# A change to a kernel

A Trainium2 kernel in raw Bass. Each change is traced through the code before it is run; then its result is given, and at the end why.

## The inputs

The reference program's inputs, by name, type and shape:

~~~text
x: float32 [8, 128, 256]
ctx_2048: float32 [8, 128, 256]
g_xattn: float32 [1]
g_ffn: float32 [1]
L0_xattn_ssm_kernel: float32 [16, 256]
L0_xattn_D: float32 [16]
L0_ffn_w_gate_up: float32 [2048, 256]
L0_ffn_w_proj: float32 [256, 1024]
~~~

## The kernel

This version passes the check below. Parts that the changes do not touch are left out, as marked.

~~~python
from contextlib import ExitStack
import concourse.bass as bass
from concourse import mybir
ALU = mybir.AluOpType
ACT = mybir.ActivationFunctionType
AX = mybir.AxisListType
F32 = mybir.dt.float32
F16 = mybir.dt.float16
BF16 = mybir.dt.bfloat16
RMAX = bass.bass_isa.ReduceOp.max
P = 128
B, D_MODEL, L = 8, 128, 256
H, HD = 16, 8
HID = 1024
LN_EPS = 1e-5
RMS_EPS = 2.0 ** -23
NB = 4
LB = L // P
UNITS = H * LB * NB
HU = LB * NB
WRAP = 12
PAIRS = 36
ROWS_A, ROWS_B = 5, 3
WIDE = 16
HG = 4
MB = HID // P
W_ORDER = (0, 2, 1, 3)
R = HID // P
GROUP = 64
CW = 512
CHUNKS = 2 * HID // CW
TOK = NB * P
def flamingo_layer(nc, x, ctx_in, g_xattn, g_ffn, w_turned, d_skip, w_gu, w_proj, out):
    ctx = ExitStack()
    with ctx:
        def sb(name, shape, dt):
            return ctx.enter_context(nc.sbuf_tensor(name, shape, dt))
        def sem(name):
            return ctx.enter_context(nc.semaphore(name))
        def view(buf, offset, *dims):
            row = 1
            for n in buf.shape[1:]:
                row *= n
            return bass.AP(tensor=buf, offset=offset, ap=[[row, P], *[list(d) for d in dims]])
        x_nat = sb("x_nat", [P, B, L], F32)
        c_nat = sb("c_nat", [P, B, L], F32)
        x1 = c_nat
        n_nat = sb("n_nat", [P, B, L], F32)
        toep = sb("toep", [P, H, L], F32)
        k_t = [sb(f"k_t{i}", [P, UNITS * WRAP], F32) for i in range(2)]
        q_t = [sb(f"q_t{i}", [P, UNITS * WRAP], F32) for i in range(2)]
        kv = [sb(f"kv{i}", [P, UNITS * PAIRS], F32) for i in range(2)]
        prod_a = sb("prod_a", [P, HU, ROWS_A, H * HD], F32)
        prod_b = sb("prod_b", [P, 2 * HG * HU * ROWS_B * WIDE], F32)
        fold_b = sb("fold_b", [P, HG * HU * WIDE], F32)
        sum_b = sb("sum_b", [P, HU, H * HD], F32)
        w_nat = sb("w_nat", [P, 2, R, L], BF16)
        wp_nat = sb("wp_nat", [P, LB, HID], BF16)
        wq = sb("wq", [P, LB, 2 * HID], BF16)
        wpq = sb("wpq", [P, R, L], BF16)
        w_abs = sb("w_abs", [P, CHUNKS, LB * CW], BF16)
        w_sgn = sb("w_sgn", [P, CHUNKS, LB * CW], BF16)
        w_scale = sb("w_scale", [P, CHUNKS, LB * CW], BF16)
        w_half = sb("w_half", [P, LB * CW], BF16)
        w_val = sb("w_val", [P, LB * CW], BF16)
        wp_abs = sb("wp_abs", [P, R, L], BF16)
        wp_sgn = sb("wp_sgn", [P, R, L], BF16)
        wp_scale = sb("wp_scale", [P, L], BF16)
# ... lines 69 to 71 left out
        anti = sb("anti", [P, P], F32)
        ones_col = sb("ones_col", [P, 2], F32)
        ones64 = sb("ones64", [P, P], BF16)
        ones8 = sb("ones8", [P, P], BF16)
        pick = sb("pick", [P, 2], BF16)
        d_row = sb("d_row", [P, H], F32)
        g_raw = sb("g_raw", [P, 2], F32)
        g_tanh = sb("g_tanh", [P, 2], F32)
# ... lines 80 to 83 left out
        minus_half = sb("minus_half", [P, NB], F32)
        s_max = sb("s_max", [P, 4], F32)
        h_scale = sb("h_scale", [P, 4], F32)
# ... lines 87 to 112 stand in the diff
        norm_ready = sem("norm_ready")
        tp_written = sem("tp_written")
        tp_read = sem("tp_read")
        k_ready = [sem(f"k_ready{i}") for i in range(2)]
        q_ready = [sem(f"q_ready{i}") for i in range(2)]
        kv_ready = [sem(f"kv_ready{i}") for i in range(2)]
        kv_first = sem("kv_first")
        y_ready = sem("y_ready")
        y_used = sem("y_used")
        sumb_ready = sem("sumb_ready")
        sum_ready = sem("sum_ready")
        scale_ready = sem("scale_ready")
        clip_ready = sem("clip_ready")
        wq_ready = sem("wq_ready")
        wpq_ready = sem("wpq_ready")
        smax_psum = sem("smax_psum")
        smax_col = sem("smax_col")
        smax_all = sem("smax_all")
        hscale_ready = sem("hscale_ready")
        tanh_ready = sem("tanh_ready")
# ... lines 133 to 136 left out
        xlo_ready = sem("xlo_ready")
# ... lines 138 to 141 left out
        hhi_ready = sem("hhi_ready")
        hsq_ready = sem("hsq_ready")
        hacc_ready = sem("hacc_ready")
        hlo_ready = [sem(f"hlo_ready{i}") for i in range(2)]
        o_ready = sem("o_ready")
        ssq_ready = sem("ssq_ready")
        ms_ready = sem("ms_ready")
        coef_ready = sem("coef_ready")
# ... lines 150 to 160 stand in the diff
            eng.tensor_tensor(view(kv[i], o0, (PAIRS, n), (HD, 4), (1, HD)),
                              view(k_t[i], k0, (WRAP, n), (0, 4), (1, HD)),
                              view(k_t[i], k0, (WRAP, n), (1, 4), (1, HD)), ALU.mult)
# ... lines 164 to 176 stand in the diff
        def _(sp):
            def halves(t, i):
                return t[NB * i:NB * (i + 1)].rearrange("b p l -> p b l")
# ... lines 180 to 193 stand in the diff
            sp.wait_ge(stored, 16 * B)
        @block.gpsimd
        def _(pool):
            steps = [0]
            def link(ins):
                steps[0] += 1
                ins.then_inc(pool_step, 1)
                pool.wait_ge(pool_step, steps[0])
            def inv_sqrt(k, n):
                pool.wait_ge(var_ready, n + 1)
# ... lines 204 to 211 stand in the diff
            def sum_rows_b(i, g):
                n = H // HG * i + g
                pool.wait_ge(y_used, HG * (n + 1))
                if i == 1 and g == 0:
                    pool.wait_ge(red_ready, NB)
                units = HG * HU
                row = [view(prod_b, n % 2 * units * ROWS_B * WIDE + r * WIDE, (ROWS_B * WIDE, units), (1, HD + 3))
                       for r in range(ROWS_B)]
                if n >= 1:
                    pool.wait_ge(sumb_ready, n)
                total = view(fold_b, 0, (WIDE, units), (1, HD + 3))
                link(nc.gpsimd.tensor_tensor(total, row[0], row[1], ALU.add))
                link(nc.gpsimd.tensor_tensor(total, total, row[2], ALU.add))
                nc.gpsimd.tensor_tensor(view(sum_b, HG * HD * g, (HD, HG), (H * HD, HU), (1, HD)),
                                        view(fold_b, 0, (HU * WIDE, HG), (WIDE, HU), (1, HD)),
                                        view(fold_b, HD, (HU * WIDE, HG), (WIDE, HU), (1, HD)),
                                        ALU.add).then_inc(sumb_ready, 1)
            def add_squares(i, m):
                n = MB * i + m
                pool.wait_ge(hsq_ready, n + 1)
                if i == 1 and m == 1:
# ... lines 233 to 240 stand in the diff
                    pool.wait_ge(tanh_ready, 1)
                c = slice(NB * i, NB * (i + 1))
                link(nc.gpsimd.tensor_tensor(ms_r[:, c], ms[:, c], minus_half[:], ALU.pow))
                nc.gpsimd.tensor_tensor(coef[:, c], ms_r[:, c], view(g_tanh, 1, (0, NB)), ALU.mult)\
                    .then_inc(coef_ready, 1)
            link(nc.gpsimd.memset(ident[:], 0.0))
            nc.gpsimd.affine_select(out=ident[:], in_=ident[:], compare_op=ALU.not_equal, fill=1.0, base=0,
                                    pattern=[[-1, P]], channel_multiplier=1).then_inc(ident_ready, 1)
# ... lines 249 to 271 stand in the diff
                                         pattern=[[-per, P // per], [0, per]], channel_multiplier=1))
# ... lines 273 to 311 stand in the diff
                    act.wait_ge(tp_written, use + n + 1)
                    for lb in range(LB):
                        ins = nc.scalar.copy(
                            view(dst, lb * NB * WRAP + 2 * n * WRAP, (WRAP, 2), (HU * WRAP, H), (1, HD)),
                            view(ps, (TP + n) * 512 + lb * 256, (P, 2), (HD, H), (1, HD)))
                    ins.then_inc(tp_read, 1)
                act.wait_ge(tp_read, use + 2)
                nc.scalar.copy(view(dst, HD, (WRAP, UNITS), (1, 4)),
                               view(dst, 0, (WRAP, UNITS), (1, 4))).then_inc(ready, 1)
            def evac_w(use, a, s):
                act.wait_ge(tp_written, use + 1)
                bank = ps[:, TP + use % 2, :].bitcast(BF16)
                nc.scalar.activation(a, bank, ACT.Abs)
                nc.scalar.activation(s, bank, ACT.Sign).then_inc(tp_read, 1)
            def evac_scale(k):
                act.wait_ge(sum_ready, k + 1)
                bank = GU + 2 * (k % 2)
# ... lines 329 to 345 stand in the diff
            act.wait_ge(sum_ready, CHUNKS + 1)
            nc.scalar.mul(wp_scale[:], ps[:, TP, 0:L], 1.0 / GROUP).then_inc(scale_ready, 1)
# ... lines 348 to 354 stand in the diff
                act.wait_ge(gate_ready, n + 1)
                if n >= 2:
                    act.wait_ge(h_ready, n - 1)
                nc.scalar.activation(silu[:, n % 2, :], ps[:, GU + 2 * (n % 2), :], ACT.Silu).then_inc(silu_ready, 1)
            def parts_of_h(i, m):
                n = MB * i + m
# ... lines 361 to 372 stand in the diff
                    if m < MB:
                        gate_silu(i, m)
# ... lines 375 to 377 left out
        def _(dve):
            steps = [0]
            def link(ins):
                steps[0] += 1
                ins.then_inc(dve_step, 1)
                dve.wait_ge(dve_step, steps[0])
            def norm_stats(src, k, i, bs):
                for b in bs:
                    last = nc.vector.bn_stats(stats[:, NB * k + b, :], src[:, NB * i + b, :])
                link(last)
                for b in bs:
                    last = nc.vector.bn_aggr(mv[:, NB * k + b, :], stats[:, NB * k + b, :])
                link(last)
                c = slice(NB * k + bs[0], NB * k + bs[-1] + 1)
                nc.vector.tensor_scalar(var_eps[:, c], mv[:, c, 1], LN_EPS, None, ALU.add).then_inc(var_ready, 1)
            def normalise(src, k, i, bs, turned):
                for b in bs:
                    o = (NB * i + b) * L
                    dst = view(n_nat, o + P - 1, (P, LB), (-1, P)) if turned else view(n_nat, o, (P, LB), (1, P))
                    nc.vector.tensor_scalar(dst, view(src, o, (P, LB), (1, P)), mv[:, NB * k + b, 0:1],
                                            rstd[:, NB * k + b:NB * k + b + 1],
                                            ALU.subtract, ALU.mult).then_inc(norm_ready, 1)
            def products(i, h):
# ... lines 401 to 404 left out
                if n >= 2 * HG and h % HG == 0:
                    dve.wait_ge(sumb_ready, n // HG - 1)
# ... lines 407 to 414 left out
                nc.vector.tensor_tensor(view(prod_b, b0 + 1, (ROWS_B * WIDE, HU), (WIDE + 1, ROWS_B), (1, HD)),
                                        view(ps, y0 + HD, (PAIRS, HU), (HD, ROWS_B), (1, HD)),
                                        view(q_t[i], q0, (WRAP, HU), (0, ROWS_B), (1, HD)),
                                        ALU.mult).then_inc(y_used, 1)
            def clip(k):
                s = w_scale[:, W_ORDER[k], :]
                dve.wait_ge(scale_ready, k + 1)
                nc.vector.tensor_scalar(s, s, 1e-8, None, ALU.max).then_inc(clip_ready, 1)
            def ternary(a, sgn, s, half, val, dst, done):
                nc.vector.tensor_scalar(half, s, 0.5, None, ALU.mult)
                link(nc.vector.tensor_tensor(val, s, a, ALU.subtract))
                link(nc.vector.tensor_tensor(val, a, val, ALU.add))
# ... lines 427 to 440 stand in the diff
                link(nc.vector.tensor_scalar(wp_half[:], wp_scale[:], 0.5, None, ALU.mult))
                s, half = view(wp_scale, 0, (0, R), (1, L)), view(wp_half, 0, (0, R), (1, L))
                link(nc.vector.tensor_tensor(wpq[:], s, wp_abs[:], ALU.subtract))
                link(nc.vector.tensor_tensor(wpq[:], wp_abs[:], wpq[:], ALU.add))
                link(nc.vector.tensor_tensor(wp_abs[:], wp_abs[:], half, ALU.is_gt))
                link(nc.vector.tensor_tensor(wpq[:], wpq[:], wp_abs[:], ALU.mult))
                nc.vector.tensor_tensor(wpq[:], wpq[:], wp_sgn[:], ALU.mult).then_inc(wpq_ready, 1)
            def hidden_scale():
                dve.wait_ge(smax_psum, 1)
                nc.vector.tensor_reduce(s_max[:, 0:1], ps[:, TP + 1, 0:2 * LB * 2 * HID // P], AX.X, ALU.max)\
                    .then_inc(smax_col, 1)
            def hidden_scale_2():
                dve.wait_ge(smax_all, 1)
                link(nc.vector.reciprocal(s_max[:, 2:3], s_max[:, 1:2]))
                link(nc.vector.scalar_tensor_tensor(h_scale[:, 0:1], s_max[:, 2:3], 0.5, s_max[:, 2:3],
                                                    ALU.mult, ALU.mult))
                link(nc.vector.scalar_tensor_tensor(h_scale[:, 1:2], h_scale[:, 0:1], RMS_EPS, h_scale[:, 0:1],
                                                    ALU.mult, ALU.mult))
            def residual(i, b):
                if i == 0 and b == 0:
                    dve.wait_ge(tanh_ready, 1)
                dve.wait_ge(red_ready, NB * i + b + 1)
                o = (NB * i + b) * L
# ... lines 464 to 470 stand in the diff
                        residual(i, b)
                    dve.wait_ge(x1_ready, NB * i + bs[-1] + 1)
                    norm_stats(x1, 2 + i, i, bs)
# ... lines 474 to 513 stand in the diff
                g0 = GROUP * n
                nc.vector.memset(ones64[g0:g0 + GROUP, g0:g0 + GROUP], 1.0)
                nc.vector.memset(pick[g0:g0 + 1, n:n + 1], 1.0).then_inc(sel_ready, 1)
            dve.wait_ge(ident_ready, 1)
            nc.vector.tensor_copy(ident_b[:], ident[:]).then_inc(sel_ready, 1)
# ... lines 519 to 569 stand in the diff
                result(1, b)
        @block.tensor
        def _(pe):
            def transpose(dst, src, start=True, stop=True):
                eye = ident if src.dtype == F32 else ident_b
                return nc.tensor.matmul(dst, src, eye[:], start=start, stop=stop, is_transpose=True,
                                        skip_group_check=True)
            def tp_bank(use):
                if use >= 2:
                    pe.wait_ge(tp_read, use - 1)
                return TP + use % 2
            def heads(src, i, use):
                for n in range(2):
                    bank = tp_bank(use + n)
                    for lb in range(LB):
                        for b in range(2):
                            last = transpose(ps[:, bank, 256 * lb + P * b:256 * lb + P * (b + 1)],
                                             src[:, NB * i + 2 * n + b, P * lb:P * (lb + 1)])
                    last.then_inc(tp_written, 1)
# ... lines 589 to 591 left out
            def q_heads(i):
                pe.wait_ge(norm_ready, NB * (i + 1))
                heads(n_nat, i, USE_Q[i])
            def conv(i, h):
                n = H * i + h
                if i == 0 and h % HG == 0:
# ... lines 598 to 607 stand in the diff
                bank = YB + n % 2
                nc.tensor.matmul(ps[:, bank, 0:2 * w], toep[:, h, P:2 * P], kv[i][:, o:o + 2 * w], start=True, stop=False)
                nc.tensor.matmul(ps[:, bank, w:2 * w], toep[:, h, 0:P], kv[i][:, o:o + w],
                                 start=False, stop=True).then_inc(y_ready, 1)
            def w_transposes(c):
                half, r0 = c * CW // HID, (c * CW % HID) // P
                if c % 2 == 0:
                    pe.wait_ge(ld_w[half], 16)
                bank = ps[:, tp_bank(USE_W[c]), :].bitcast(BF16)
                for n in range(LB):
                    for r in range(CW // P):
                        o = CW * n + P * r
                        last = transpose(bank[:, o:o + P], w_nat[:, half, r0 + r, P * n:P * (n + 1)])
                last.then_inc(tp_written, 1)
            def group_sums(k):
                c = W_ORDER[k]
                pe.wait_ge(tp_read, USE_W[c] + 1)
                if k >= 2:
                    pe.wait_ge(scale_ready, k - 1)
                bank = GU + 2 * (k % 2)
                for n in range(LB):
                    last = nc.tensor.matmul(ps[:, bank + n, :], ones64[:], w_abs[:, c, CW * n:CW * (n + 1)],
                                            start=True, stop=True)
                last.then_inc(sum_ready, 1)
            def wp_transposes():
                pe.wait_ge(ld_w[2], 16)
                for n in range(2):
                    bank = ps[:, tp_bank(USE_WP + n), :].bitcast(BF16)
                    for r in range(R // 2 * n, R // 2 * (n + 1)):
                        for d in range(LB):
                            o = L * (r % (R // 2)) + P * d
                            last = transpose(bank[:, o:o + P], wp_nat[:, d, r::R])
                    last.then_inc(tp_written, 1)
            def wp_sums():
                pe.wait_ge(consts_ready, 1)
                pe.wait_ge(tp_read, N_USES)
                pe.wait_ge(scale_ready, CHUNKS)
                for r in range(R):
                    last = nc.tensor.matmul(ps[:, TP, 0:L], ones8[:], wp_abs[:, r, :], start=(r == 0), stop=(r == R - 1))
                last.then_inc(sum_ready, 1)
            def pick_scales():
                pe.wait_ge(clip_ready, CHUNKS)
                for c in range(CHUNKS):
                    for r in range(LB * CW // P):
                        o = 2 * (LB * CW // P * c + r)
                        last = nc.tensor.matmul(ps[:, TP + 1, o:o + 2], w_scale[:, c, P * r:P * (r + 1)],
                                                pick[:], start=True, stop=True)
                last.then_inc(smax_psum, 1)
            def reduce_rows(i, second):
                if second:
                    pe.wait_ge(sumb_ready, H // HG * (i + 1))
                else:
                    pe.wait_ge(y_used, H * (i + 1))
                    if i == 0:
                        pe.wait_ge(scale_ready, CHUNKS)
                    else:
                        pe.wait_ge(h_ready, MB)
                for b in range(NB):
                    for lb in range(LB):
                        u = lb * NB + b
                        dst = ps[:, GU + b, P * lb:P * (lb + 1)]
                        if second:
                            last = transpose(dst, sum_b[:, u, :], False, lb == LB - 1)
                        else:
                            for r in range(ROWS_A):
                                transpose(dst, prod_a[:, u, r, :], lb == 0 and r == 0, False)
# ... lines 674 to 689 stand in the diff
                n = MB * i + m
                bank = GU + 2 * (n % 2)
# ... lines 692 to 700 stand in the diff
                    for d in range(LB):
                        for part in range(2):
                            last = nc.tensor.matmul(ps[:, bank + half, :],
                                                    wq[:, d, HID * half + P * m:HID * half + P * (m + 1)],
                                                    xt[i][:, part, d, :],
                                                    start=(d == 0 and part == 0), stop=(d == 1 and part == 1))
# ... lines 707 to 717 stand in the diff
                    if b == 0:
                        pe.wait_ge(hhi_ready, MB * i + m + 1)
                    for part in range(2):
                        if b == 0 and part == 1:
                            pe.wait_ge(hlo_ready[i], m + 1)
                        last = nc.tensor.matmul(ps[:, bank, 0:L], (h_hi, h_lo)[part][:, m, t], wpq[:, m, :],
                                                start=(m == 0 and part == 0), stop=(m == MB - 1 and part == 1))
# ... lines 725 to 788 stand in the diff
    from concourse.bass_utils import run_bass_kernel_spmd
    nc = bacc.Bacc("TRN2", target_bir_lowering=False, num_devices=1)
    turned = np.zeros((H, P + L), np.float32)
    turned[:, :L] = np.asarray(L0_xattn_ssm_kernel)[:, ::-1]
# ... lines 793 to 802 left out
~~~

## The check

Each version is built for the chip and then run in the instruction-level simulator with its race detector on. The run must end, and the outputs must be finite and agree with the reference within bounds. A version can fail by a data race, a semaphore race, a deadlock, NaN or inf, wrong values, a read of memory that it has not written, or a refusal by the build. The simulator fills memory that was never written with NaN and refuses most reads of bytes that still belong to an earlier tile. The race detector takes semaphore waits and drains, with what follows from them, as order. Queue order serves between TensorE's matmuls and transposes, except in the row-tile case below; on another engine it does not order a compute instruction's write after an earlier compute instruction's read, whatever the distance. It also counts as data races, when nothing orders them, two engines on one PSUM bank and 32-partition quadrant, reads included; two matmuls from different row tiles of one tiling mode into one bank and quadrant; and two Pool instructions in which different Q7 cores both read or both write the same 16 partitions, the cores being counted from each operand's start partition. A wait on an engine's compute instruction covers its earlier compute instructions. Most reads of SBUF or PSUM bytes last written under another tensor's name are refused, padding included.

## Change 1, to the kernel above

~~~diff
--- before.py
+++ after.py
@@ -87,26 +87,30 @@
         ms = sb("ms", [P, 2 * NB], F32)
         ms_r = sb("ms_r", [P, 2 * NB], F32)
         coef = sb("coef", [P, 2 * NB], F32)
-        h_val = sb("h_val", [P, 2, TOK], F32)
+        h_free = sb("h_free", [P, 2, TOK], F32)
         d_eye = kv[1][:, 0:H * P].rearrange("p (h m) -> p h m", h=H)
         xt = [k_t[i][:, 0:1024].bitcast(F16).rearrange("p (s d t) -> p s d t", s=2, d=LB) for i in range(2)]
         h_hi = kv[0][:, 0:2048].bitcast(F16).rearrange("p (m t) -> p m t", m=MB)
         h_lo = kv[0][:, 2048:4096].bitcast(F16).rearrange("p (m t) -> p m t", m=MB)
         silu = w_nat[:, 0].rearrange("p r l -> p (r l)").bitcast(F32).rearrange("p (n t) -> p n t", n=2)
-        h_sq = w_nat[:, 1].rearrange("p r l -> p (r l)").bitcast(F32).rearrange("p (n t) -> p n t", n=2)
+        h_sq = [q_t[0][:, TOK * n:TOK * (n + 1)] for n in range(3)] + [k_t[1][:, 2 * TOK:3 * TOK]]
+        h_val = [h_free[:, 0, :], h_free[:, 1, :], k_t[0][:, 2 * TOK:3 * TOK]]
         h_acc = wp_nat[:, 0, :].bitcast(F32)
         ps = ctx.enter_context(nc.psum_tensor("ps", [P, 8, 512], F32))
-        TP, YB, GU = 0, 2, 4
+        TP, YB, GU, XT = 0, 2, 4, 6
+        OUT = (TP, TP + 1, YB, YB + 1)
         ld_ctx = [sem(f"ld_ctx{i}") for i in range(2)]
         ld_x = [sem(f"ld_x{i}") for i in range(2)]
         ld_t = [sem(f"ld_t{g}") for g in range(H // HG)]
-        ld_small = sem("ld_small")
+        ld_d = sem("ld_d")
+        ld_g = sem("ld_g")
         ld_w = [sem(f"ld_w{n}") for n in range(3)]
         ident_ready = sem("ident_ready")
         consts_ready = sem("consts_ready")
         sel_ready = sem("sel_ready")
         pool_step = sem("pool_step")
         dve_step = sem("dve_step")
+        deye_ready = sem("deye_ready")
         diag_ready = sem("diag_ready")
         var_ready = sem("var_ready")
         rstd_ready = sem("rstd_ready")
@@ -150,11 +154,12 @@
         y_out = sem("y_out")
         stored = sem("stored")
         USE_K = (0, 6)
-        USE_Q = (2, 8)
-        USE_W = {0: 4, 2: 5, 1: 10, 3: 11}
+        USE_Q = (2, 10)
+        USE_W = {0: 4, 2: 5, 1: 8, 3: 9}
         USE_WP = 12
         N_USES = USE_WP + 2
         ADDS = MB - 1
+        Q_STEPS = (1, 1, 1, 2)
         def pair_products(eng, i, g):
             n = HG * HU
             k0, o0 = g * n * WRAP, g * n * PAIRS
@@ -164,13 +169,13 @@
             eng.tensor_tensor(view(kv[i], o0 + 4 * HD, (PAIRS, n), (1, 4)),
                               view(k_t[i], k0, (WRAP, n), (1, 4)),
                               view(k_t[i], k0 + 4, (WRAP, n), (1, 4)), ALU.mult)\
-               .then_inc(kv_first if i == 0 and g < 2 else kv_ready[i], 1)
+               .then_inc(kv_first if i == 0 and g < 3 else kv_ready[i], 1)
         def turned_x(i, part, n):
             return xt[i][:, part, :, 2 * P * n:2 * P * (n + 1)].rearrange("p d (b t) -> p b d t", b=2)
         def low_part(eng, i, m):
             n = MB * i + m
             eng.wait_ge(hhi_ready, n + 1)
-            eng.tensor_tensor(h_lo[:, m, :], h_val[:, n % 2, :], h_hi[:, m, :], ALU.subtract)\
+            eng.tensor_tensor(h_lo[:, m, :], h_val[n % len(h_val)], h_hi[:, m, :], ALU.subtract)\
                .then_inc(hlo_ready[i], 1)
         block = ctx.enter_context(nc.Block())
         @block.sync
@@ -180,14 +185,14 @@
             def load_toeplitz(g):
                 src = bass.AP(tensor=w_turned.tensor, offset=HG * g * (P + L), ap=[[1, P], [P + L, HG], [1, L]])
                 sp.dma_start(toep[:, HG * g:HG * (g + 1), :], src).then_inc(ld_t[g], 16)
+            sp.dma_start(x_nat[:, 0:NB, :], halves(x, 0)).then_inc(ld_x[0], 16)
             sp.dma_start(c_nat[:, 0:NB, :], halves(ctx_in, 0)).then_inc(ld_ctx[0], 16)
-            sp.dma_start(x_nat[:, 0:NB, :], halves(x, 0)).then_inc(ld_x[0], 16)
             load_toeplitz(0)
             load_toeplitz(1)
             load_toeplitz(2)
             load_toeplitz(3)
+            sp.dma_start(x_nat[:, NB:B, :], halves(x, 1)).then_inc(ld_x[1], 16)
             sp.dma_start(c_nat[:, NB:B, :], halves(ctx_in, 1)).then_inc(ld_ctx[1], 16)
-            sp.dma_start(x_nat[:, NB:B, :], halves(x, 1)).then_inc(ld_x[1], 16)
             for tb in range(B):
                 sp.wait_ge(y_out, tb + 1)
                 sp.dma_start(out[tb], x1[:, tb, :]).then_inc(stored, 16)
@@ -204,8 +209,12 @@
                 c = k if isinstance(k, slice) else slice(NB * k, NB * (k + 1))
                 nc.gpsimd.tensor_tensor(rstd[:, c], var_eps[:, c], minus_half[:, 0:c.stop - c.start], ALU.pow)\
                     .then_inc(rstd_ready, 1)
+            def d_on_diagonal(g):
+                nc.gpsimd.tensor_tensor(d_eye[:, HG * g:HG * (g + 1), :], view(anti, 0, (0, HG), (1, P)),
+                                        view(d_row, HG * g, (1, HG), (0, P)), ALU.mult).then_inc(deye_ready, 1)
             def diagonal(g):
                 h = slice(HG * g, HG * (g + 1))
+                pool.wait_ge(deye_ready, g + 1)
                 pool.wait_ge(ld_t[g], 16)
                 nc.gpsimd.tensor_tensor(toep[:, h, P:2 * P], toep[:, h, P:2 * P], d_eye[:, h, :], ALU.add)\
                     .then_inc(diag_ready, 1)
@@ -233,8 +242,8 @@
                     pool.wait_ge(ssq_ready, 1)
                 if m >= 2:
                     pool.wait_ge(hacc_ready, ADDS * i + m - 1)
-                first = h_sq[:, 0, :] if m == 1 else h_acc
-                nc.gpsimd.tensor_tensor(h_acc, first, h_sq[:, m % 2, :], ALU.add).then_inc(hacc_ready, 1)
+                first = h_sq[(n - 1) % len(h_sq)] if m == 1 else h_acc
+                nc.gpsimd.tensor_tensor(h_acc, first, h_sq[n % len(h_sq)], ALU.add).then_inc(hacc_ready, 1)
             def coefs(i):
                 pool.wait_ge(ms_ready, i + 1)
                 if i == 0:
@@ -249,23 +258,33 @@
             link(nc.gpsimd.memset(anti[:], 0.0))
             link(nc.gpsimd.affine_select(out=anti[:], in_=anti[:], compare_op=ALU.not_equal, fill=1.0, base=1 - P,
                                          pattern=[[1, P]], channel_multiplier=1))
-            nc.gpsimd.memset(minus_half[:], -0.5)
+            link(nc.gpsimd.memset(minus_half[:], -0.5))
             for n in range(2):
                 pool.dma_start(w_nat[:, n, :, :], w_gu[HID * n:HID * (n + 1)].rearrange("(p r) l -> p r l", r=R))\
                     .then_inc(ld_w[n], 16)
             pool.dma_start(wp_nat[:], w_proj.rearrange("(t p) n -> p t n", p=P)).then_inc(ld_w[2], 16)
-            pool.wait_ge(ld_small, 48)
-            link(nc.gpsimd.tensor_tensor(d_eye, view(anti, 0, (0, H), (1, P)), view(d_row, 0, (1, H), (0, P)), ALU.mult))
             inv_sqrt(0, 0)
+            pool.wait_ge(ld_d, 16)
+            d_on_diagonal(0)
+            d_on_diagonal(1)
             diagonal(0)
             diagonal(1)
+            d_on_diagonal(2)
+            diagonal(2)
+            d_on_diagonal(3)
+            diagonal(3)
             pool.wait_ge(k_ready[0], 1)
-            pair_products(nc.gpsimd, 0, 2)
-            diagonal(2)
             pair_products(nc.gpsimd, 0, 3)
-            diagonal(3)
+            sum_rows_b(0, 0)
+            pool.wait_ge(diag_ready, H // HG)
+            pool.wait_ge(k_ready[1], 1)
+            pair_products(nc.gpsimd, 1, 0)
+            sum_rows_b(0, 1)
             inv_sqrt(1, 1)
-            sum_rows_b(0, 0)
+            pair_products(nc.gpsimd, 1, 1)
+            sum_rows_b(0, 2)
+            pair_products(nc.gpsimd, 1, 2)
+            sum_rows_b(0, 3)
             link(nc.gpsimd.memset(ones8[:], 1.0))
             per = GROUP // R
             link(nc.gpsimd.affine_select(out=ones8[:], in_=ones8[:], compare_op=ALU.is_ge, fill=0.0, base=0,
@@ -273,39 +292,29 @@
             nc.gpsimd.affine_select(out=ones8[:], in_=ones8[:], compare_op=ALU.is_ge, fill=0.0, base=per - 1,
                                     pattern=[[per, P // per], [0, per]],
                                     channel_multiplier=-1).then_inc(consts_ready, 1)
-            sum_rows_b(0, 1)
-            pool.wait_ge(diag_ready, H // HG)
-            pool.wait_ge(k_ready[1], 1)
-            pair_products(nc.gpsimd, 1, 0)
-            sum_rows_b(0, 2)
-            sum_rows_b(0, 3)
-            pair_products(nc.gpsimd, 1, 1)
+            inv_sqrt(slice(2 * NB, 2 * NB + 2), 2)
+            inv_sqrt(slice(2 * NB + 2, 3 * NB), 3)
             pool.wait_ge(smax_col, 1)
             nc.gpsimd.partition_all_reduce(s_max[:, 1:2], s_max[:, 0:1], P, RMAX).then_inc(smax_all, 1)
-            inv_sqrt(slice(2 * NB, 2 * NB + 2), 2)
-            inv_sqrt(slice(2 * NB + 2, 3 * NB), 3)
-            pair_products(nc.gpsimd, 1, 2)
             pair_products(nc.gpsimd, 1, 3)
             for m in range(MB):
                 low_part(pool, 0, m)
+                if m % 2 == 0:
+                    sum_rows_b(1, m // 2)
                 if m >= 1:
                     add_squares(0, m)
-                if m % 2 == 1:
-                    sum_rows_b(1, m // 2)
-            coefs(0)
             inv_sqrt(slice(3 * NB, 3 * NB + 2), 4)
             inv_sqrt(slice(3 * NB + 2, 4 * NB), 5)
+            coefs(0)
             for m in range(1, MB):
                 add_squares(1, m)
             coefs(1)
         @block.scalar
         def _(act):
-            act.dma_start(d_row[:], bass.AP(tensor=d_skip.tensor, offset=0, ap=[[0, P], [1, H]])).then_inc(ld_small, 16)
+            act.dma_start(d_row[:], bass.AP(tensor=d_skip.tensor, offset=0, ap=[[0, P], [1, H]])).then_inc(ld_d, 16)
             for n, g in enumerate((g_xattn, g_ffn)):
                 act.dma_start(g_raw[:, n:n + 1], bass.AP(tensor=g.tensor, offset=0, ap=[[0, P], [1, 1]]))\
-                   .then_inc(ld_small, 16)
-            act.wait_ge(ld_small, 48)
-            nc.scalar.activation(g_tanh[:], g_raw[:], ACT.Tanh).then_inc(tanh_ready, 1)
+                   .then_inc(ld_g, 16)
             steps = [0]
             def evac_heads(dst, use, ready):
                 for n in range(2):
@@ -329,17 +338,19 @@
                 nc.scalar.mul(w_scale[:, W_ORDER[k], :], view(ps, bank * 512, (1, LB * CW)), 1.0 / GROUP)\
                     .then_inc(scale_ready, 1)
             evac_heads(k_t[0], USE_K[0], k_ready[0])
+            act.wait_ge(ld_g, 32)
+            nc.scalar.activation(g_tanh[:], g_raw[:], ACT.Tanh).then_inc(tanh_ready, 1)
             evac_heads(q_t[0], USE_Q[0], q_ready[0])
             for c in W_ORDER[:2]:
                 evac_w(USE_W[c], w_abs[:, c, :], w_sgn[:, c, :])
             evac_scale(0)
             evac_scale(1)
             evac_heads(k_t[1], USE_K[1], k_ready[1])
-            evac_heads(q_t[1], USE_Q[1], q_ready[1])
             for c in W_ORDER[2:]:
                 evac_w(USE_W[c], w_abs[:, c, :], w_sgn[:, c, :])
             evac_scale(2)
             evac_scale(3)
+            evac_heads(q_t[1], USE_Q[1], q_ready[1])
             for n in range(2):
                 r = slice(n * R // 2, (n + 1) * R // 2)
                 evac_w(USE_WP + n, wp_abs[:, r, :], wp_sgn[:, r, :])
@@ -348,7 +359,7 @@
             def x_high(i):
                 for n in range(2):
                     act.wait_ge(xt_psum, 2 * i + n + 1)
-                    nc.scalar.copy(turned_x(i, 0, n), view(ps, (TP + n) * 512, (256, 2), (P, LB), (1, P)))\
+                    nc.scalar.copy(turned_x(i, 0, n), view(ps, (XT + n) * 512, (256, 2), (P, LB), (1, P)))\
                        .then_inc(xhi_ready, 1)
             def gate_silu(i, m):
                 n = MB * i + m
@@ -361,12 +372,11 @@
                 act.wait_ge(h_ready, n + 1)
                 if i == 1 and m == 0:
                     act.wait_ge(o_ready, NB)
-                nc.scalar.copy(h_hi[:, m, :], h_val[:, n % 2, :]).then_inc(hhi_ready, 1)
-                if m >= 2:
-                    act.wait_ge(hacc_ready, ADDS * i + max(1, m - 2))
-                elif i == 1:
-                    act.wait_ge(hacc_ready, ADDS)
-                nc.scalar.square(h_sq[:, m % 2, :], h_val[:, n % 2, :]).then_inc(hsq_ready, 1)
+                nc.scalar.copy(h_hi[:, m, :], h_val[n % len(h_val)]).then_inc(hhi_ready, 1)
+                if n >= len(h_sq):
+                    last = n - len(h_sq)
+                    act.wait_ge(hacc_ready, ADDS * (last // MB) + max(1, last % MB))
+                nc.scalar.square(h_sq[n % len(h_sq)], h_val[n % len(h_val)]).then_inc(hsq_ready, 1)
             for i in range(2):
                 x_high(i)
                 for m in range(MB + 1):
@@ -427,14 +437,17 @@
                 link(nc.vector.tensor_tensor(a, a, half, ALU.is_gt))
                 link(nc.vector.tensor_tensor(val, val, a, ALU.mult))
                 nc.vector.tensor_tensor(dst, val, sgn, ALU.mult).then_inc(done, 1)
-            def quantise(k):
-                c = W_ORDER[k]
+            def quantise(k, n=0):
+                c, steps = W_ORDER[k], Q_STEPS[k]
                 dve.wait_ge(clip_ready, k + 1)
-                dve.wait_ge(wq_ready, k) if k else None
-                dst = wq[:, :, CW * c:CW * (c + 1)]
-                pair = lambda t: t.rearrange("p (d j) -> p d j", d=LB)
-                ternary(*(pair(t) for t in (w_abs[:, c, :], w_sgn[:, c, :], w_scale[:, c, :], w_half[:], w_val[:])),
-                        dst, wq_ready)
+                if k:
+                    dve.wait_ge(wq_ready, sum(Q_STEPS[:k]) + n)
+                size = LB // steps
+                j = slice(CW * size * n, CW * size * (n + 1))
+                pair = lambda t: t.rearrange("p (d j) -> p d j", d=size)
+                ternary(pair(w_abs[:, c, j]), pair(w_sgn[:, c, j]), pair(w_scale[:, c, j]),
+                        pair(w_half[:, 0:CW * size]), pair(w_val[:, 0:CW * size]),
+                        wq[:, size * n:size * (n + 1), CW * c:CW * (c + 1)], wq_ready)
             def quantise_projection():
                 dve.wait_ge(scale_ready, CHUNKS + 1)
                 link(nc.vector.tensor_scalar(wp_scale[:], wp_scale[:], 1e-8, None, ALU.max))
@@ -464,7 +477,7 @@
                 nc.vector.scalar_tensor_tensor(
                     view(x1, o, (P, LB), (1, P)), view(ps, (GU + b) * 512 + P - 1, (P, LB), (-1, P)),
                     g_tanh[:, 0:1], view(x_nat, o, (P, LB), (1, P)), ALU.mult, ALU.add).then_inc(x1_ready, 1)
-            def second_norm(i, between):
+            def second_norm(i):
                 for n in range(2):
                     bs = (2 * n, 2 * n + 1)
                     for b in bs:
@@ -474,40 +487,38 @@
                 for n in range(2):
                     dve.wait_ge(rstd_ready, 3 + 2 * i + n)
                     normalise(x1, 2 + i, i, (2 * n, 2 * n + 1), False)
-                    if n == 0:
-                        between()
             def x_low(i):
                 for n in range(2):
                     dve.wait_ge(xhi_ready, 2 * i + n + 1)
                     nc.vector.tensor_tensor(turned_x(i, 1, n),
-                                            view(ps, (TP + n) * 512, (256, 2), (P, LB), (1, P)),
+                                            view(ps, (XT + n) * 512, (256, 2), (P, LB), (1, P)),
                                             turned_x(i, 0, n), ALU.subtract).then_inc(xlo_ready, 1)
             def hidden(i, m):
                 n = MB * i + m
                 dve.wait_ge(up_ready, n + 1)
                 dve.wait_ge(silu_ready, n + 1)
-                if n >= 2:
-                    dve.wait_ge(hhi_ready, n - 1)
-                    dve.wait_ge(hsq_ready, n - 1)
-                    if m >= 2:
-                        dve.wait_ge(hlo_ready[i], m - 1)
-                    else:
-                        dve.wait_ge(hlo_ready[0], MB - 1 + m)
-                nc.vector.scalar_tensor_tensor(h_val[:, n % 2, :], ps[:, GU + 2 * (n % 2) + 1, :], h_scale[:, 0:1],
+                if n >= len(h_val):
+                    last = n - len(h_val)
+                    dve.wait_ge(hhi_ready, last + 1)
+                    dve.wait_ge(hsq_ready, last + 1)
+                    dve.wait_ge(hlo_ready[last // MB], last % MB + 1)
+                nc.vector.scalar_tensor_tensor(h_val[n % len(h_val)], ps[:, GU + 2 * (n % 2) + 1, :], h_scale[:, 0:1],
                                                silu[:, n % 2, :], ALU.mult, ALU.mult).then_inc(h_ready, 1)
             def mean_squares(i):
                 dve.wait_ge(ssq_ready, i + 1)
-                nc.vector.tensor_scalar(ms[:, NB * i:NB * (i + 1)], ps[:, YB, 0:NB], 1.0 / HID, h_scale[:, 1:2],
+                nc.vector.tensor_scalar(ms[:, NB * i:NB * (i + 1)], ps[:, OUT[0], L:L + NB], 1.0 / HID, h_scale[:, 1:2],
                                         ALU.mult, ALU.add).then_inc(ms_ready, 1)
             def result(i, b):
                 tb = NB * i + b
                 dve.wait_ge(coef_ready, i + 1)
                 dve.wait_ge(o_ready, tb + 1)
-                nc.vector.scalar_tensor_tensor(x1[:, tb, :], ps[:, TP + tb % 2, 0:L], coef[:, tb:tb + 1],
+                nc.vector.scalar_tensor_tensor(x1[:, tb, :], ps[:, OUT[b], 0:L], coef[:, tb:tb + 1],
                                                x1[:, tb, :], ALU.mult, ALU.add).then_inc(y_out, 1)
             nc.vector.memset(ones_col[:], 1.0)
             nc.vector.memset(fold_b[:], 0.0)
-            nc.vector.memset(prod_b[:], 0.0)
+            rows = 2 * HG * HU * ROWS_B
+            nc.vector.memset(view(prod_b, 0, (WIDE, rows), (1, ROWS_B)), 0.0)
+            nc.vector.memset(view(prod_b, HD + 1, (WIDE, rows), (1, ROWS_B - 1)), 0.0)
             nc.vector.memset(pick[:], 0.0)
             link(nc.vector.memset(ones64[:], 0.0))
             for n in range(P // GROUP):
@@ -519,51 +530,55 @@
             half = tuple(range(NB))
             dve.wait_ge(ld_x[0], 16)
             norm_stats(x_nat, 0, 0, half)
+            dve.wait_ge(rstd_ready, 1)
+            normalise(x_nat, 0, 0, half, True)
             dve.wait_ge(k_ready[0], 1)
             pair_products(nc.vector, 0, 0)
-            dve.wait_ge(rstd_ready, 1)
-            normalise(x_nat, 0, 0, half, True)
             pair_products(nc.vector, 0, 1)
+            pair_products(nc.vector, 0, 2)
             dve.wait_ge(q_ready[0], 1)
             for h in range(H):
                 products(0, h)
-                if h == 6:
+                if h == 5:
+                    clip(0)
+                    quantise(0)
+                if h == 8:
                     dve.wait_ge(ld_x[1], 16)
                     norm_stats(x_nat, 1, 1, half)
-                if h == 8:
+                if h == 10:
                     dve.wait_ge(rstd_ready, 2)
                     normalise(x_nat, 1, 1, half, True)
-            clip(0)
-            quantise(0)
-            clip(1)
-            quantise(1)
+                if h == 12:
+                    clip(1)
+                    quantise(1)
             clip(2)
             clip(3)
+            quantise(2)
+            second_norm(0)
+            dve.wait_ge(q_ready[1], 1)
             hidden_scale()
-            def first_of_second_half():
-                hidden_scale_2()
-                dve.wait_ge(q_ready[1], 1)
-                products(1, 0)
-                products(1, 1)
-            second_norm(0, first_of_second_half)
             x_low(0)
+            products(1, 0)
+            hidden_scale_2()
+            products(1, 1)
             for m in range(MB):
                 hidden(0, m)
                 if m < MB - 1:
                     products(1, 2 * m + 2)
                     products(1, 2 * m + 3)
-                if m in (1, 2):
-                    quantise(1 + m)
+                if m < Q_STEPS[3]:
+                    quantise(3, m)
             quantise_projection()
-            mean_squares(0)
-            second_norm(1, lambda: None)
-            for b in range(NB):
-                result(0, b)
+            second_norm(1)
             x_low(1)
             for m in range(MB):
                 hidden(1, m)
+                if m == 0:
+                    mean_squares(0)
                 if m >= 1:
                     low_part(dve, 1, m - 1)
+                if 1 <= m <= NB:
+                    result(0, m - 1)
             low_part(dve, 1, MB - 1)
             mean_squares(1)
             for b in range(NB):
@@ -598,10 +613,10 @@
                     pe.wait_ge(diag_ready, h // HG + 1)
                 if h % HG == 0:
                     g = h // HG
-                    if i == 0 and g < 2:
+                    if i == 0 and g < 3:
                         pe.wait_ge(kv_first, g + 1)
                     else:
-                        pe.wait_ge(kv_ready[i], g + 1 if i else g - 1)
+                        pe.wait_ge(kv_ready[i], g + 1 if i else 1)
                 if n >= 2:
                     pe.wait_ge(y_used, n - 1)
                 o, w = h * HU * PAIRS, NB * PAIRS
@@ -674,16 +689,11 @@
                     if second:
                         last.then_inc(red_ready, 1)
             def x_transposes(i):
-                if i == 0:
-                    pe.wait_ge(scale_ready, CHUNKS + 1)
-                    pe.wait_ge(smax_col, 1)
-                else:
-                    pe.wait_ge(y_out, NB)
                 for n in range(2):
                     pe.wait_ge(norm_ready, NB * (2 + i) + 2 * n + 2)
                     for b in range(2):
                         for d in range(LB):
-                            last = transpose(ps[:, TP + n, 256 * b + P * d:256 * b + P * (d + 1)],
+                            last = transpose(ps[:, XT + n, 256 * b + P * d:256 * b + P * (d + 1)],
                                              n_nat[:, NB * i + 2 * n + b, P * d:P * (d + 1)])
                     last.then_inc(xt_psum, 1)
             def gate_up(i, m):
@@ -692,9 +702,9 @@
                 if m == 0:
                     pe.wait_ge(xlo_ready, 2 * i + 2)
                 if n == 0:
-                    pe.wait_ge(wq_ready, 2)
+                    pe.wait_ge(wq_ready, sum(Q_STEPS[:2]))
                 if n == MB // 2:
-                    pe.wait_ge(wq_ready, CHUNKS)
+                    pe.wait_ge(wq_ready, sum(Q_STEPS))
                 if n >= 2:
                     pe.wait_ge(h_ready, n - 1)
                 for half, ready in enumerate((gate_ready, up_ready)):
@@ -707,11 +717,13 @@
                     last.then_inc(ready, 1)
             def project(i, b):
                 tb = NB * i + b
-                bank = TP + tb % 2
-                if b >= 2:
-                    pe.wait_ge(y_out, tb - 1)
+                bank = OUT[b]
+                if i == 1:
+                    pe.wait_ge(y_out, b + 1)
                 elif b == 0:
-                    pe.wait_ge(xlo_ready, 2 * i + 2)
+                    pe.wait_ge(scale_ready, CHUNKS + 1)
+                    pe.wait_ge(smax_col, 1)
+                    pe.wait_ge(y_used, 2 * H)
                     pe.wait_ge(wpq_ready, 1)
                 t = slice(P * b, P * (b + 1))
                 for m in range(MB):
@@ -725,64 +737,58 @@
                 last.then_inc(o_ready, 1)
             def sum_squares(i):
                 pe.wait_ge(hacc_ready, ADDS * (i + 1))
-                pe.wait_ge(y_used, 2 * H)
                 for b in range(NB):
-                    last = nc.tensor.matmul(ps[:, YB, b:b + 1], h_acc[:, P * b:P * (b + 1)], ones_col[:, 0:1],
+                    last = nc.tensor.matmul(ps[:, OUT[0], L + b:L + b + 1], h_acc[:, P * b:P * (b + 1)], ones_col[:, 0:1],
                                             start=True, stop=True)
                 last.then_inc(ssq_ready, 1)
             pe.wait_ge(ident_ready, 1)
             ctx_heads(0)
-            conv(0, 0)
-            conv(0, 1)
             q_heads(0)
-            for h in range(2, H):
+            for h in range(H):
                 conv(0, h)
-                if h == 3:
+                if h == 1:
                     pe.wait_ge(sel_ready, 3)
                     w_transposes(W_ORDER[0])
-                if h == 4:
                     w_transposes(W_ORDER[1])
                 if h == 5:
                     group_sums(0)
-                if h == 6:
                     group_sums(1)
+                if h == 7:
                     ctx_heads(1)
-                if h == 8:
-                    q_heads(1)
                 if h == 9:
                     w_transposes(W_ORDER[2])
-                if h == 10:
                     w_transposes(W_ORDER[3])
                 if h == 11:
                     group_sums(2)
                 if h == 12:
                     group_sums(3)
-                if h == 13:
-                    wp_transposes()
             reduce_rows(0, False)
-            wp_sums()
-            pick_scales()
             reduce_rows(0, True)
+            q_heads(1)
             conv(1, 0)
             conv(1, 1)
+            pick_scales()
+            wp_transposes()
             x_transposes(0)
+            wp_sums()
             for m in range(MB):
                 gate_up(0, m)
                 if m < MB - 1:
                     conv(1, 2 * m + 2)
                     conv(1, 2 * m + 3)
             reduce_rows(1, False)
-            sum_squares(0)
             reduce_rows(1, True)
             for b in range(NB):
                 project(0, b)
             x_transposes(1)
+            sum_squares(0)
             for m in range(MB):
                 gate_up(1, m)
             project(1, 0)
+            project(1, 1)
             sum_squares(1)
-            for b in range(1, NB):
-                project(1, b)
+            project(1, 2)
+            project(1, 3)
 def kernel(x, ctx_2048, g_xattn, g_ffn, L0_xattn_ssm_kernel, L0_xattn_D, L0_ffn_w_gate_up, L0_ffn_w_proj):
     import numpy as np
     import concourse.bacc as bacc
~~~

### Trace

1. Diff by hunk, in order.
   - Buffers: `h_val` becomes `h_free` plus `k_t[0][1024:1536]`. `h_sq` becomes three parts of `q_t[0]` plus `k_t[1][1024:1536]`. `XT = 6`, and `OUT` names banks 0 to 3.
   - Semaphores: `ld_small` splits into `ld_d` and `ld_g`; `deye_ready` is new.
   - Uses: `USE_Q[1]` is 10, `USE_W` of chunks 1 and 3 is 8 and 9, and `Q_STEPS` is new. `kv_first` covers g<3.
   - sync: load order changes.
   - Pool: `d_on_diagonal` per group; the order of sums, pair products and norms changes.
   - ScalarE: tanh is later, `q_t[1]` is evacuated after `evac_scale(3)`, x is read from banks 6 and 7, and `h_sq` becomes a ring of four.
   - DVE: `quantise` takes steps, `h_val` is a ring of three, `prod_b` gets a partial memset, and the order changes.
   - PE: `kv_first` counts and `Q_STEPS` sums; `x_transposes` drops two waits; `project` uses `OUT`; `sum_squares` uses `OUT[0]`; `q_heads(1)`, `pick_scales`, `wp_transposes` and `wp_sums` are reordered.

2. Does the partial memset of `prod_b` leave read bytes unwritten? Row r receives data at r+1..r+8 of its 16, and the sum reads 0..10. Row 0 needs 0, 9, 10; row 1 needs 0, 1, 10; row 2 needs 0, 1, 2. The memsets write 0..2 and 9..10 over 2·4·8·3 = 192 rows. Every read element is written, and the link after `memset(ones64[:], 0.0)` orders the memsets before the products.

3. `h_sq[0..2]` covers columns 0..1535 of `q_t[0]`, whose length is 16·2·4·12 = 1536. The last readers are `products(0, 15)` on DVE. ScalarE's first square follows `act.wait_ge(h_ready, n + 1)`, an increment by DVE after those products. The view keeps the tensor's name.

4. `h_sq[3]` is in `k_t[1][1024:1536]`, which `pair_products(1, 3)` reads on Pool at 1152..1535. The square at n=3 needs h_ready 4. `hidden(0, 3)` waits `hlo_ready[0]` for 1, which comes from Pool's `low_part(0, 0)`, after the pair products. Ordered.

5. `h_val[2]` is in `k_t[0]`, read by Pool's `pair_products(0, 3)`. That raises `kv_ready[0]`, conv(0,12) waits for it, and the y products wait on conv, so `hidden(0, 2)` follows. Reuse at n=3 waits on hhi 1, hsq 1 and hlo 1. Closed by those three lines.

6. The square ring: n=4 waits hacc 1, n=7 waits hacc 3, n=12 has last=8 and waits 7+1=8. Add m=1 consumes squares 0 and 1, and add j consumes square j. The counts fit.

7. `kv_first` receives three increments on DVE and `kv_ready[0]` one on Pool; conv waits for 1, 2, 3 and then `kv_ready[0]` 1. `d_on_diagonal(g)` raises `deye_ready` to g+1 before `diagonal(g)` reads. `pair_products(1, 0)` overwrites `d_eye` only after diag_ready 4. These close.

8. Can the first half hang? PE takes uses 0..13 as K0, Q0, W0, W2, K1, W1, W3, Q1, WP; ScalarE evacuates in that order. DVE at h=10 needs rstd 2, which needs Pool past `sum_rows_b(0, 1)` and k_ready[1]; PE runs `ctx_heads(1)` after conv 7, which needs no later DVE work. In the loop, Pool's `sum_rows_b(1, 1)` needs y_used 24, which is `products(1, 7)` after `hidden(0, 2)`, already released. No cycle appears.

9. The TP banks after the reorder. `q_heads(1)` runs `heads` with uses 10 and 11. `tp_bank(11)` waits `tp_read` for 10 and returns TP + 1, which is bank 1. The transposes fill bank 1, columns 0..511, and raise `tp_written` to 12. ScalarE's `evac_heads(q_t[1], USE_Q[1], ...)` then reads `(TP + n) * 512` with n=1, raising `tp_read` to 12.

10. What does PE do next? `conv(1, 0)` (n=16) waits y_used 15 and kv_ready[1] 1; `conv(1, 1)` waits y_used 16. Both concern banks 2 and 3. Then `pick_scales` waits only `pe.wait_ge(clip_ready, CHUNKS)` and writes `ps[:, TP + 1, o:o + 2]` for o = 0, 2, ..., 62, in bank 1.

11. Does any of those waits imply `tp_read` 12? clip_ready 4 comes from DVE's `clip(3)`, which needs scale_ready 4. On ScalarE `evac_scale(3)` now comes before `evac_heads(q_t[1], ...)`, so it proves nothing about the Q evacuation. y_used 16 is DVE's `products(0, 15)`, and kv_ready[1] 1 is from Pool's `pair_products(1, 0)`. Neither follows ScalarE's read of use 11. In the old order `wp_sums()` came before `pick_scales()` and held `pe.wait_ge(tp_read, N_USES)`, which covered every evacuation. That cover is gone here.

12. So PE's write to bank 1 columns 0..63 and ScalarE's read of bank 1 are unordered. They are the same bytes and the same bank in all four quadrants. The Trainium skill's PSUM page says two engines on one bank and quadrant at once collide, reads included.

13. A second place: `wp_transposes()` follows `pick_scales()`. Use 12 waits tp_read 11 and takes bank 0; use 13 waits tp_read 12 and writes bank 1. DVE's `hidden_scale` reads `ps[:, TP + 1, 0:64]` and signals `smax_col`, but PE waits for `smax_col` only in `project(0, 0)`, much later. `tp_read` 12 is ScalarE's and says nothing about DVE's read. This also is unordered, and the maximum could be taken from transposed weights.

14. The remaining PSUM moves are brief. `x_transposes` writes banks 6 and 7 after norm_ready, which follows DVE's residual reads there. `gate_up(i, 0)` waits xlo 2 or 4 before those banks are reused. `project(0, 0)` waits y_used 32 before banks 2 and 3. `sum_squares(0)` follows `project(0, 0)` on PE, and DVE's first read of bank 0 waits ssq_ready. These hold.

15. Ranking: no build refusal, unwritten read or cycle turned up. The unordered accesses of bank 1 exist on every schedule, first `pick_scales` against the Q evacuation, then `wp_transposes` against `hidden_scale`. The forecast is that the race detector reports a data race on PSUM bank TP + 1.

Verdict before the run: it fails with a data race (chance of passing: 4 in 100).

### Result

The version failed with a data race.

~~~text
PsumBankConflict: PSUM bank conflict (core 0): Activation READ(ps) and the earlier PE WRITE(ps) both use PSUM bank 1, partitions 0-31, and nothing orders them: the earlier instruction is PE instruction #167 and engine Activation is only synchronized with PE instructions through #152.
Prior Instruction I-1152 :  PE Matmult out=[dt.float32@ps_set+532:[[4096, 128], [1, 2]]] in=[dt.bfloat16@pick_set:[[2, 128], [1, 2]], dt.bfloat16@w_scale_set+1280:[[4096, 128], [1, 128]]] start_tensor_calc=True stop_tensor_calc=True tile_size=(128, 128) tile_position=(0, 0) 
Current Instruction I-321 : ACT TensorCopy wait:S[tp_written]>=12 out=[dt.float32@q_t1_set+24:[[1536, 128], [12, 2], [96, 16], [1, 8]]] in=[dt.float32@ps_set+512:[[4096, 128], [1, 256]]] 
~~~

## Trying a fix

Step 12 found it: the PE write at `ps_set+532` is column 20 of bank 1, from `pick_scales`; the Activation read at `ps_set+512`, waiting `tp_written` 12, evacuates use 11. The repair needs `tp_read` 12 there and, for step 13, `smax_col` 1 before use 13.

~~~diff
--- before.py
+++ after.py
@@ -648,4 +648,6 @@
                 pe.wait_ge(ld_w[2], 16)
                 for n in range(2):
+                    if n == 1:
+                        pe.wait_ge(smax_col, 1)
                     bank = ps[:, tp_bank(USE_WP + n), :].bitcast(BF16)
                     for r in range(R // 2 * n, R // 2 * (n + 1)):
@@ -663,4 +665,5 @@
             def pick_scales():
                 pe.wait_ge(clip_ready, CHUNKS)
+                pe.wait_ge(tp_read, USE_Q[1] + 2)
                 for c in range(CHUNKS):
                     for r in range(LB * CW // P):
~~~

`tp_read` 12 follows ScalarE's last read of the Q heads, and `smax_col` 1 follows DVE's read of the maxima, so both overwrites of bank 1 are ordered. The new waits need only work already released: `q_heads(1)`, `reduce_rows(0, True)` and `pick_scales` precede them on PE, and DVE's `second_norm(0)` needs only Pool norms before `smax_col`. No cycle is seen. The remaining risk is a hidden second fault in the large reordering or behind left-out lines. Chance of passing: 85 in 100.

The patched version passed the check.

The run confirms that, with both waits in, the check ends clean; it was not run on a chip. The patch cures the bank 1 reuse. Neither hunk ran alone, so the need for `smax_col` rests on step 13. The forecast's "needs only Pool norms" is false: `second_norm(0)` also waits `red_ready`, and DVE then waits `q_ready[1]`. Given up: use 13 and later PE work ahead of `hidden_scale`'s read. The same wait in `project(0, 0)` is now redundant.

## Why change 1 failed

The rule that decides the case is that two engines must not use one bank and quadrant unordered, reads included; it is in the message and on the Trainium skill's PSUM page. Before the change `wp_sums()` stood in front of `pick_scales()`, and `wp_transposes()` came before both.

A chip is open to harm: an early PE write replaces transposed query values before the copy, and a simultaneous one is a bank collision. Not run on a chip.

The trace in hindsight. Steps 9 to 12 decided it: they name the bank, the pair and the lost `tp_read` wait, and the message confirms the bank and the pair; the lost wait is read from the code. One count is false: step 1 says that `x_transposes` drops two waits, but the diff removes three, two for i == 0 and `pe.wait_ge(y_out, NB)` for i == 1; nothing later in the trace rests on it.

Step 13's second fault, `wp_transposes()` at use 13 writing bank 1 against the read in `hidden_scale`, is also unordered in the code, but no message reports it. The patched version closes it with its own wait. The first run had reached `pick_scales`, so it had already run the first half's part of steps 2, 7 and 8. It stopped before `tp_read` 12, too early to test steps 3 to 6, the loop in step 8 and step 14; the patched version keeps those lines and passed.

To carry over. When PE work that borrows a transpose bank is moved ahead of the call whose wait covered that bank's evacuations, check that its remaining waits follow the other engine's last read; a producer's count such as `clip_ready` proves nothing about a read that the reader's queue now issues later.
